# A change to a kernel

A Trainium2 kernel in raw Bass. Each change is traced through the code before it is run; then its result is given, and at the end why.

## The inputs

From the reference program:

~~~python
kernel_name = 'mk_seq_postln_d1_jaxref_r4_d4c86f'
_drawn_inputs = setup_inputs
def setup_inputs(seed: int=0):
    np.random.seed(seed)
    _w = jnp.asarray
    def _L0_attn_setup():
        import jax, jax.numpy as jnp
        import numpy as np
        B, T, D = (2, 512, 1024)
        H = 32
        HKV = 1
        HD = D // H
        key = jax.random.key(seed)
        ks = jax.random.split(key, 9)
        s = lambda fan_in: 1.0 / np.sqrt(fan_in)
        return {'x': jax.random.normal(ks[0], (B, T, D), dtype=jnp.float32), 'wq_w': jax.random.normal(ks[1], (H * HD, D), dtype=jnp.float32) * s(D), 'wq_b': jax.random.normal(ks[2], (H * HD,), dtype=jnp.float32) * 0.02, 'wk_w': jax.random.normal(ks[3], (HKV * HD, D), dtype=jnp.float32) * s(D), 'wk_b': jax.random.normal(ks[4], (HKV * HD,), dtype=jnp.float32) * 0.02, 'wv_w': jax.random.normal(ks[5], (HKV * HD, D), dtype=jnp.float32) * s(D), 'wv_b': jax.random.normal(ks[6], (HKV * HD,), dtype=jnp.float32) * 0.02, 'wo_w': jax.random.normal(ks[7], (D, H * HD), dtype=jnp.float32) * s(H * HD), 'wo_b': jax.random.normal(ks[8], (D,), dtype=jnp.float32) * 0.02}
    _L0_attn_in = _L0_attn_setup()
    def _L0_ffn_setup():
        import jax, jax.numpy as jnp
        import numpy as np
        FP8_MAX = 448.0
        EPS = 1e-12
        key = jax.random.key(seed)
        kx, kw = jax.random.split(key)
        x = jax.random.normal(kx, (8, 512, 1024), dtype=jnp.float32)
        weight = jax.random.normal(kw, (1024, 1024), dtype=jnp.float32) * 0.02
        return {'x': x, 'weight': weight}
    _L0_ffn_in = _L0_ffn_setup()
    _d = {'L0_attn_x': _L0_attn_in['x'], 'L0_attn_wq_w': _L0_attn_in['wq_w'], 'L0_attn_wq_b': _L0_attn_in['wq_b'], 'L0_attn_wk_w': _L0_attn_in['wk_w'], 'L0_attn_wk_b': _L0_attn_in['wk_b'], 'L0_attn_wv_w': _L0_attn_in['wv_w'], 'L0_attn_wv_b': _L0_attn_in['wv_b'], 'L0_attn_wo_w': _L0_attn_in['wo_w'], 'L0_attn_wo_b': _L0_attn_in['wo_b'], 'L0_ffn_weight': _L0_ffn_in['weight']}
    _x0 = _d['L0_attn_x']
    _d['L0_attn_x'] = jax.random.normal(jax.random.fold_in(jax.random.key(seed), 1), (2, 2048, 1024), dtype=_x0.dtype)
    del _x0
    return _d
def setup_inputs(seed=0):
    import zlib
    import numpy as np
    out = dict(_drawn_inputs(seed))
    spreads = {}
    factors = {'L0_attn_wq_b': 31.818, 'L0_attn_wk_b': 64.0, 'L0_attn_wo_b': 3.015}
    for name, (base, spread) in spreads.items():
        noise = np.random.default_rng([zlib.crc32(name.encode()), seed]).standard_normal(out[name].shape)
        drawn = base * np.exp(spread * noise) if base else spread * noise
        out[name] = jnp.asarray(drawn.astype(out[name].dtype))
    for name, factor in factors.items():
        out[name] = (out[name] * factor).astype(out[name].dtype)
    return out
~~~

## The kernel

This version passes the check below. Parts that the changes do not touch are left out, as marked.

~~~python
from contextlib import ExitStack
import concourse.bass as bass
from concourse import mybir
F32 = mybir.dt.float32
F32R = mybir.dt.float32r
BF16 = mybir.dt.bfloat16
I32 = mybir.dt.int32
ALU = mybir.AluOpType
ACT = mybir.ActivationFunctionType
AX = mybir.AxisListType
RMAX = bass.bass_isa.ReduceOp.max
P = 128
FP8_MAX = 448.0
# ... lines 14 to 17 left out
def build(nc, x_t, x, w_qkv, b_qkv, w_o, b_o, w_f, out, B, T, H):
    D = x.shape[1]
    HD = D // H
    KT = D // P
    NB = 512
    TB = B * T // NB
    JB = T // NB
    QT = NB // P
    TT = T // P
    TILES = B * TT
    HG = P // HD
    G = H // HG
    MT = G + 1
    NH = D // 512
    SR = 3 * HD
    SM = SR + 2
    SCALE = float(HD) ** -0.5
    SAFE_NORMS = (EXP_SAFE / SCALE) ** 2
    SLOTS = QT
    REPS = HD // HG
    FIXED = 4 + HG
    LN = 7
    LN2 = 6
    assert KT == B * G // 2
# ... lines 42 to 49 stand in the diff
    x_tiles = x.rearrange("(n p) d -> n p d", p=P)
    out_tiles = out.rearrange("(n p) d -> n p d", p=P)
    ctx = ExitStack()
    def sem(name):
        return ctx.enter_context(nc.semaphore(name))
    with ctx:
        def sb(name, shape, dt=F32, stack=ctx):
            return stack.enter_context(nc.sbuf_tensor(name, shape, dt))
        ident = sb("ident", [P, P])
        ident_bf = sb("ident_bf", [P, P], BF16)
        mask_bf = sb("mask_bf", [P, P], BF16)
        amax_x = sb("amax_x", [P, TILES])
        amax_w = sb("amax_w", [P, KT])
# ... lines 63 to 68 stand in the diff
            xt_raw = sb("xt_raw", [P, KT, NB], F32, s)
            xt_hi = sb("xt_hi", [P, 2, KT, NB], F32R, s)
            xt_lo0 = sb("xt_lo0", [P, KT, NB], F32R, s)
            with ExitStack() as s_stage:
                w_stage = sb("w_stage", [P, 2, KT, P], F32, s_stage)
            xt_lo1 = sb("xt_lo1", [P, KT, NB], F32R, s)
            kv = sb("kv", [P, TB, NB], F32, s)
            bias = sb("bias", [P, MT], F32, s)
            head_sum = sb("head_sum", [P, P], F32R, s)
            raw = sb("raw", [P, 2, NB], F32, s)
            sq = sb("sq", [P, 2, NB], F32R, s)
# ... lines 80 to 91 stand in the diff
        with ExitStack() as s:
            wo_hi = sb("wo_hi", [P, KT, D], F32R, s)
            bo = sb("bo", [P, D], F32, s)
# ... lines 95 to 110 stand in the diff
                end_res = sb("end_res", [P, QT, D], F32, s_end)
# ... lines 112 to 125 stand in the diff
            wf_lo = sb("wf_lo", [P, KT, D], F32R, s)
            s.enter_context(nc.sbuf_tensor("res_place", [P, D], F32))
            wf = sb("wf", [P, KT, D], F32, s)
            x1 = sb("x1", [P, 4, D], F32, s)
            x_sim = sb("x_sim", [P, 2, D], F32, s)
            xs_hi = sb("xs_hi", [P, 2, KT, P], F32R, s)
            xs_lo = sb("xs_lo", [P, 2, KT, P], F32R, s)
            y2 = sb("y2", [P, 2, D], F32, s)
            stats2 = sb("stats2", [P, 2, NH, 6], F32, s)
            moments2 = sb("moments2", [P, 2, 4], F32, s)
        bank = ctx.enter_context(nc.psum_tensor("bank", [P, 8, 512], F32))
        Y_BANK, DEN_BANK, KV_BANK = 7, 6, 6
# ... lines 138 to 147 left out
        qkv_done = sem("qkv_done")
# ... lines 149 to 151 left out
        norm_read = sem("norm_read")
        hi_cut = sem("hi_cut")
        lo_cut = sem("lo_cut")
# ... lines 155 to 161 stand in the diff
        k_sq = sem("k_sq")
# ... lines 163 to 174 stand in the diff
        m_turned = sem("m_turned")
        m_hi_cut, m_lo_cut = sem("m_hi_cut"), sem("m_lo_cut")
        m_sent = sem("m_sent")
        attend_go = sem("attend_go")
        wo_in = [sem(f"wo_in{i}") for i in range(4)]
# ... lines 180 to 186 stand in the diff
        masked = sem("masked")
        pv_done = sem("pv_done")
        acc_done = sem("acc_done")
        den_done = sem("den_done")
        den_read = sem("den_read")
        spread_done = sem("spread_done")
# ... lines 193 to 199 left out
        end_in = [sem(f"end_in{t}") for t in range(QT)]
        res_ready = sem("res_ready")
        ln1 = sem("ln1")
        x1_sent = sem("x1_sent")
        end_sent = sem("end_sent")
        piece_in = sem("piece_in")
        piece_clip = sem("piece_clip")
        piece_sent = sem("piece_sent")
# ... lines 208 to 221 left out
        SEQ_GROUPS = JB * G
        def key_tiles(j):
            return QT * (j + 1)
        def group(b, j, gp, r):
            return b * SEQ_GROUPS + (j * G + r) + gp * 2
# ... lines 227 to 229 left out
        def projected(b, j, gp):
            return b * TT + (j - 1) * QT + gp
        def stored_alone(b, j, gp):
            return b * (TT - QT) + (j - 1) * QT + gp
        def first_query(j, t):
            return P * max(0, t - QT * j)
        def pairs_of_groups(eng, b, body):
            for j in range(JB):
                first, last = int(j == 0), int(j == JB - 1)
# ... lines 239 to 250 left out
        def wait_apart(eng, semaphore, value):
            eng.wait_ge(semaphore, value)
            eng.sem_inc(passed, 1)
        def one(ap):
            return ap.rearrange("p a n -> p (a n)")
# ... lines 256 to 259 left out
        def _(sp):
# ... lines 261 to 270 left out
            for m in range(1, MT):
                load_w(m)
            sp.dma_start(wf_tile[:], w_f[:, 0]).then_inc(wf_tile_in, 16)
            with sp.Fori(1, TB) as tb:
                for half in range(2):
                    k = slice(half * KT // 2, (half + 1) * KT // 2)
                    sp.wait_ge(xt_cut, tb * 2 + (half + 1))
                    sp.dma_start(xt_raw[:, k], x_t[bass.ds(tb, 1), :, k].rearrange("a p k n -> p (a k) n")).then_inc(xt_in, 16)
                    wait_apart(sp, xt_in, tb * 32 + 16 * (half + 1))
                sp.wait_ge(wf_tile_read, tb + 1)
                sp.dma_start(wf_tile[:], one(w_f[:, bass.ds(tb, 1)])).then_inc(wf_tile_in, 16)
# ... lines 282 to 290 stand in the diff
            sp.sem_inc(project_over, 1)
            needed = sp.value_load(flag[0:1, 0:1], min_val=0, max_val=1)
# ... lines 293 to 302 stand in the diff
                            head = bass.ds(hp * 2 + r, 1)
                            sp.wait_ge(m_turned, n + 1)
                            for rows, src in ((0, q_hi_m), (HD, q_lo_m), (2 * HD, q_hi_m)):
                                sp.dma_start(q_m[rows:rows + HD, r].bitcast(F32).rearrange("p (t n) -> p t n", n=NB),
# ... lines 307 to 328 stand in the diff
                        sp.wait_ge(piece_sent, piece * 16 + 16)
                        sp.dma_start(wf_piece[:], one(w_f[:, bass.ds(piece, 1)])).then_inc(piece_in, 16)
                    if j > 0:
                        tile = projected(b, j, gp)
                        sp.wait_ge(x1_sent, stored_alone(b, j, gp) * 16 + 16)
# ... lines 334 to 342 stand in the diff
                    if j > 0:
                        sp.wait_ge(ln1, tile * LN + (LN + 6))
                        sp.dma_start(x1_d[bass.ds(tile, 1)].rearrange("a p d -> p (a d)"), res[:]).then_inc(x1_sent, 16)
                pairs_of_groups(sp, b, body)
                for t in range(QT):
                    tile = projected(b, JB, t)
                    if t == 0:
                        sp.wait_ge(pv_done, (b + 1) * SEQ_STEPS + SLOTS)
                        sp.wait_ge(acc_done, (b + 1) * SEQ_STEPS + SLOTS)
                    sp.dma_start(end_res[:, t], x_tiles[bass.ds(tile, 1)].rearrange("a p d -> p (a d)")).then_inc(end_in[t], 16)
            sp.wait_ge(den_done, B * SEQ_GROUPS + 2)
            sp.wait_ge(piece_sent, 16 * (KT + 1))
            for k in range(KT):
                sp.dma_start(wf[:, k], wf_sim_d[:, k]).then_inc(wf_in[k], 16)
            sp.wait_ge(x1_sent, 16 * (TILES - B * QT + 1))
            for r in range(4):
                sp.dma_start(x1[:, r], x1_d[r]).then_inc(x1_in[r], 16)
            sp.wait_ge(end_sent, 16 * QT * (B + 1))
            with sp.Fori(1, TILES // 4) as i:
                for r in range(4):
                    sp.wait_ge(f_read, i * 4 + r + 1)
                    sp.dma_start(x1[:, r], x1_d[bass.ds(i * 4 + r, 1)].rearrange("a p d -> p (a d)")).then_inc(x1_in[r], 16)
# ... lines 365 to 367 left out
        def _(pool):
            pool.sem_inc(xt_cut, 2)
            nc.gpsimd.memset(ident[:], 0.0).then_inc(consts, 1)
            nc.gpsimd.memset(mask_bf[:], 0.0).then_inc(consts, 1)
# ... lines 372 to 375 left out
            nc.gpsimd.affine_select(out=ident[:], in_=ident[:], compare_op=ALU.not_equal, fill=1.0,
                                    base=0, pattern=[[-1, P]], channel_multiplier=1).then_inc(consts, 1)
            nc.gpsimd.affine_select(out=mask_bf[:], in_=mask_bf[:], compare_op=ALU.is_ge, fill=MASKED,
                                    base=0, pattern=[[-1, P]], channel_multiplier=1).then_inc(consts, 1)
            for h in range(HG):
                pool.wait_ge(consts, 7 + h)
# ... lines 382 to 387 stand in the diff
                wait_apart(pool, done, before + (NH + 2))
                nc.gpsimd.tensor_tensor(moments[:, 2:3], moments[:, 1:2], exponent[:], ALU.pow).then_inc(done, 1)
            def cut_x(i, r):
                tb = i * 2 + r
                wait_apart(pool, qkv_done, tb * MT + MT)
                if r == 1:
                    pool.wait_ge(w_cut, MT)
                for half in range(2):
                    k = slice(half * KT // 2, (half + 1) * KT // 2)
# ... lines 397 to 400 left out
                    nc.gpsimd.tensor_tensor(xt_lo[r][:, k], xt_raw[:, k], xt_hi[:, r, k].bitcast(F32), ALU.subtract).then_inc(xt_cut, 1)
            cut_x(0, 1)
            with pool.Fori(1, TB // 2) as i:
                for r in range(2):
                    cut_x(i, r)
# ... lines 406 to 428 stand in the diff
                    if j > 0:
                        tile = projected(b, j, gp)
                        wait_apart(pool, att_hi_cut, tile + 1)
                        heads = att[:, (j - 1) % 2 * G:(j - 1) % 2 * G + G, bass.ds(gp * P, P)]
                        nc.gpsimd.tensor_tensor(att_lo[:], heads, att_hi[:].bitcast(F32), ALU.subtract).then_inc(att_cut, 1)
                    for r in range(2):
                        n, s0 = group(b, j, gp, r), step(b, j, gp, r)
                        for i in range(QT):
                            t = QT * j + i
                            off = first_query(j, t)
                            wait_apart(pool, p_done, s0 * 2 + (2 * t + 4))
                            tri = prob[:, t % SLOTS, :, off:off + P]
                            nc.gpsimd.affine_select(out=tri, in_=tri, compare_op=ALU.is_ge, fill=0.0, base=0,
                                                    pattern=[[0, HG], [1, P]], channel_multiplier=-1).then_inc(masked, 1)
                        if j > 0 and r == 0:
                            pool.wait_ge(res_in, stored_alone(b, j, gp) * 16 + 16)
                            nc.gpsimd.tensor_tensor(res[:], res[:], bo[:], ALU.add).then_inc(res_ready, 1)
# ... lines 446 to 448 left out
                for t in range(QT):
                    tile = projected(b, JB, t)
                    pool.wait_ge(att_hi_cut, tile + 1)
                    heads = att[:, (JB - 1) % 2 * G:(JB - 1) % 2 * G + G, t * P:(t + 1) * P]
# ... lines 453 to 480 left out
        def _(act):
# ... lines 482 to 499 left out
            def send(tb, m):
                act.wait_ge(lo_cut, tb * G + (m + 3))
                rows = slice(m * P, (m + 1) * P)
                act.dma_start(q_hi_d[bass.ds(tb, 1), rows].rearrange("a p n -> p (a n)"), part_hi[:, m % 2].bitcast(F32)).then_inc(part_sent[m % 2], 16)
                act.dma_start(q_lo_d[bass.ds(tb, 1), rows].rearrange("a p n -> p (a n)"), part_lo[:, m % 2].bitcast(F32)).then_inc(part_sent[m % 2], 16)
            def add_bias(tb, m, at):
                act.wait_ge(qkv_done, tb * MT + (at + 1 + 2 * MT))
                if m == G:
                    nc.scalar.activation(one(kv[:, bass.ds(tb, 1)]), bank[:, KV_BANK], ACT.Identity, bias=bias[:, m:m + 1]).then_inc(raw_ready, 1)
                else:
                    u = tb * G + m
                    act.wait_ge(lo_cut, u + 1)
                    nc.scalar.activation(raw[:, m % 2], bank[:, m % 2], ACT.Identity, bias=bias[:, m:m + 1]).then_inc(raw_ready, 1)
                    act.wait_ge(norm_done, u + 1)
                    nc.scalar.activation(sq[:, m % 2], bank[:, m % 2], ACT.Square, bias=bias[:, m:m + 1]).then_inc(sq_ready, 1)
            with act.Fori(0, TB - 1) as tb:
                for m in range(MT):
                    add_bias(tb, m, m)
                    if m >= 1:
                        send(tb, m - 1)
            def square_keys(tb):
                act.wait_ge(centred, tb // JB + 1)
# ... lines 522 to 532 stand in the diff
                if m >= 1:
                    send(TB - 1, m - 1)
# ... lines 535 to 547 stand in the diff
            act.wait_ge(qkv_done, (TB + 2) * MT)
            act.dma_start(bo[:], b_o).then_inc(bo_in, 16)
            for k in range(4):
                upper_wo(k)
            for k in range(4, KT):
                act.wait_ge(wo_cut, k - 3)
# ... lines 554 to 558 left out
            with act.If(needed == 1):
                act.sem_inc(m_sent, 32 * JB)
                with act.Fori(0, B) as b:
                    with act.Fori(0, H) as h:
                        act.wait_ge(m_lo_cut, b * H + h + 2)
# ... lines 564 to 567 left out
            with act.Fori(0, B) as b:
                act.wait_ge(end_sent, b * (16 * QT) + 16 * QT)
                act.wait_ge(ln1, b * (TT * LN) + LN)
                def body(j, gp, first, last):
                    for r in range(2):
                        s0 = step(b, j, gp, r)
                        for t in range(key_tiles(j)):
                            off = first_query(j, t)
                            act.wait_ge(pv_done, s0 + (t + 1))
                            act.wait_ge(acc_done, s0 + (t + 1))
                            for p in range(2):
                                act.wait_ge(s_done, s0 * 2 + (2 * t + p + 2))
                                nc.scalar.activation(prob[:, t % SLOTS, 2 * p:2 * p + 2, off:NB], bank[:, 2 * p:2 * p + 2, off:NB],
                                                     ACT.Exp, scale=SCALE).then_inc(p_done, 1)
                            if t == 1 and not (first and r == 0):
                                act.wait_ge(pv_done, s0 + SLOTS)
                                nc.scalar.activation(group_before(j, gp, r), bank[:, 4 + (1 - r)], ACT.Copy).then_inc(pv_moved, 1)
                            if j > 0 and r == 0 and t == key_tiles(j) // 2 - 1:
                                act.wait_ge(att_ready, b * SEQ_GROUPS + (j * G + 2))
                                act.wait_ge(y_done, projected(b, j, gp) * 2 + 4)
                                heads = att[:, (j - 1) % 2 * G:(j - 1) % 2 * G + G, bass.ds(gp * P, P)]
                                nc.scalar.activation(att_hi[:], heads, ACT.Copy).then_inc(att_hi_cut, 1)
                pairs_of_groups(act, b, body)
                act.wait_ge(pv_done, (b + 1) * SEQ_STEPS + SLOTS)
                nc.scalar.activation(att[:, (JB - 1) % 2 * G + G - 1], bank[:, 5], ACT.Copy).then_inc(pv_moved, 1)
                def end_store(t):
                    tile = projected(b, JB, t)
                    act.wait_ge(ln1, tile * LN + (LN + 6))
                    act.dma_start(x1_d[bass.ds(tile, 1)].rearrange("a p d -> p (a d)"), end_res[:, t]).then_inc(end_sent, 16)
                for t in range(QT):
                    act.wait_ge(att_ready, b * SEQ_GROUPS + (SEQ_GROUPS + 2))
                    act.wait_ge(y_done, projected(b, JB, t) * 2 + 2)
                    heads = att[:, (JB - 1) % 2 * G:(JB - 1) % 2 * G + G, t * P:(t + 1) * P]
                    nc.scalar.activation(end_hi[:, t % 2], heads, ACT.Copy).then_inc(att_hi_cut, 1)
# ... lines 602 to 628 left out
        def _(dve):
# ... lines 630 to 661 left out
            def cut_queries(tb, m, at):
# ... lines 663 to 670 left out
                if m == 1:
                    dve.wait_ge(wf_tile_in, tb * 16 + 16)
                    nc.vector.tensor_reduce(amax_w[:, bass.ds(tb, 1)], wf_tile[:], AX.X, ALU.max, apply_absolute_value=True).then_inc(wf_tile_read, 1)
            def sum_keys(tb, at):
                dve.wait_ge(raw_ready, tb * MT + (at + 3))
                nc.vector.reduce_sum(centre_part[0:SR, bass.ds(tb, 1)], one(kv[0:SR, bass.ds(tb, 1)]), AX.X).then_inc(k_summed, 1)
# ... lines 677 to 681 left out
            def centre_keys(b):
                keys = kv[0:SR, b * JB:(b + 1) * JB]
                dve.wait_ge(k_summed, TB + 2 * b)
                nc.vector.reduce_sum(centre[0:SR, b:b + 1], centre_part[0:SR, b * JB:(b + 1) * JB], AX.X).then_inc(k_summed, 1)
                dve.wait_ge(k_summed, TB + 2 * b + 1)
                nc.vector.tensor_scalar(centre[0:SR, b:b + 1], centre[0:SR, b:b + 1], 1.0 / T, None, ALU.mult).then_inc(k_summed, 1)
                dve.wait_ge(k_summed, TB + 2 * b + 2)
# ... lines 689 to 696 stand in the diff
            sum_keys(TB - 1, 0)
            for m in range(G):
                cut_queries(TB - 1, m, m + 1)
                if m < 2:
                    centre_keys(m)
                if m == 2:
                    dve.wait_ge(v_turned, 1)
                    nc.vector.tensor_copy(v_t[:].rearrange("p t q d -> p (t q d)"), bank[:, 4:6].rearrange("p a n -> p (a n)")).then_inc(v_copied, 1)
# ... lines 705 to 712 left out
            nc.vector.memset(small[:, 0:3], 0.0).then_inc(bound_steps, 1)
# ... lines 714 to 763 left out
            with dve.Fori(0, B) as b:
                def body(j, gp, first, last):
                    for r in range(2):
# ... lines 767 to 769 left out
                        for t in range(NT):
                            off = first_query(j, t)
                            if t >= 1:
                                dve.wait_ge(p_done, s0 * 2 + (2 * t + 4))
                                if t >= QT * j:
                                    dve.wait_ge(masked, n * QT + (t - QT * j + 1))
                                new = prob[:, t % SLOTS, :, off:NB]
                                if t == 1:
                                    if off > 0:
                                        nc.vector.tensor_copy(acc[:, r, :, 0:off], prob[:, 0, :, 0:off])
                                    nc.vector.tensor_tensor(acc[:, r, :, off:NB], prob[:, 0, :, off:NB], new, ALU.add).then_inc(acc_done, 2)
                                else:
                                    dve.wait_ge(acc_done, s0 + (t + SLOTS))
                                    nc.vector.tensor_tensor(acc[:, r, :, off:NB], acc[:, r, :, off:NB], new, ALU.add).then_inc(acc_done, 1)
                            if t == 2 and not (first and r == 0):
                                invert(n - 1)
                            if t == 3 and not (first and r == 0):
                                normalise_group(n - 1, group_before(j, gp, r))
                            if j == 0 and r == 0 and t == 2:
                                piece = b * (G // 2) + gp
                                dve.wait_ge(piece_in, piece * 16 + 16)
                                nc.vector.tensor_scalar(wf_piece[:], wf_piece[:], small[:, 15:16], FP8_MAX, ALU.mult, ALU.min).then_inc(piece_clip, 1)
                                dve.wait_ge(piece_clip, piece * 2 + 1)
                                nc.vector.tensor_scalar(wf_piece[:], wf_piece[:], -FP8_MAX, None, ALU.max).then_inc(piece_clip, 1)
                            if j > 0:
                                tile = projected(b, j, gp)
                                if r == 1 and t == 1:
                                    add_residual(res[:], tile, 0, Y_BANK)
                                if r == 1 and t == min(NT // 2 + 4, NT - 1):
                                    add_residual(res[:], tile, 1, Y_BANK)
                                    dve.wait_ge(y_read, tile * 2 + 4)
                                    moments_of(res[:], stats[:, 0], moments[:, 0], ln1, tile * LN + LN)
                                if r == 1 and t == NT - 1:
                                    normalise(res[:], moments[:, 0], ln1, tile * LN + LN)
                                    largest(res[:], tile)
                pairs_of_groups(dve, b, body)
                invert(b * SEQ_GROUPS + (SEQ_GROUPS - 1))
                normalise_group(b * SEQ_GROUPS + (SEQ_GROUPS - 1), att[:, (JB - 1) % 2 * G + G - 1])
# ... lines 808 to 871 left out
        def _(pe):
# ... lines 873 to 886 left out
            def project(tb, r, m):
# ... lines 888 to 892 left out
                dst = bank[:, m % 2 if m < G else KV_BANK]
                for k in range(KT):
                    if k % (KT // 2) == 0:
                        pe.wait_ge(xt_cut, tb * 2 + (2 + k // (KT // 2) + 1))
                    for a, c in THREE:
                        last = nc.tensor.matmul(dst, (w_hi, w_lo)[a][:, m, k], (xt_hi[:, r], xt_lo[r])[c][:, k],
# ... lines 899 to 909 left out
            def turn_values():
                pe.wait_ge(raw_ready, (TB - 1) * MT + 3)
                for tt in range(TILES):
                    tb, q = tt // QT, tt % QT
                    last = nc.tensor.transpose(bank[:, 4 + tt // (TILES // 2), tt % (TILES // 2) * HD:(tt % (TILES // 2) + 1) * HD],
                                               kv[SR:P, tb, q * P:(q + 1) * P], ident[SR:P, SR:P])
                last.then_inc(v_turned, 1)
            def key_norm(tb):
# ... lines 918 to 920 left out
                nc.tensor.matmul(bank[:, 6 + tb % 2], head_sum[0:HD, :], k_square[0:HD, tb % 2], start=True, stop=True).then_inc(k_norm_done, 1)
# ... lines 922 to 932 left out
            pe.wait_ge(flag_ready, 1)
            needed = pe.value_load(flag[0:1, 0:1], min_val=0, max_val=1)
# ... lines 935 to 941 stand in the diff
                            pe.wait_ge(m_q_in[r], b * (48 * H // 2) + hp * 48 + 48)
                            for q in range(TT):
                                pe.wait_ge(m_s_read, n * TT + (q + 1))
                                if q == 0:
                                    pe.wait_ge(m_lo_cut, n + 1)
                                queries = q_m[:, r, q * P:(q + 1) * P]
                                for c in range(q // 4 + 1):
# ... lines 949 to 961 stand in the diff
                for i in range(len(todo) * part // parts, len(todo) * (part + 1) // parts):
                    k, a, c = todo[i]
                    last = nc.tensor.matmul(bank[:, y_bank], (hi, lo)[a][:, k], (wo_hi, wo_lo)[c][:, k, cols],
# ... lines 965 to 977 stand in the diff
                    for h in range(HG):
                        for c in range(QT):
                            last = nc.tensor.matmul(bank[c * HD:(c + 1) * HD, DEN_BANK, 0:P], head_col[:, h], acc[:, r, h, c * P:(c + 1) * P],
                                                    start=(h == 0), stop=(h == HG - 1), skip_group_check=True)
                    last.then_inc(den_done, 1)
                def spread_out(n):
                    pe.wait_ge(den_read, n + 1)
# ... lines 985 to 991 stand in the diff
                    NT = key_tiles(j)
                    for r in range(2):
                        n, s0 = group(b, j, gp, r), step(b, j, gp, r)
                        for t in range(NT):
                            if t + 1 < NT:
                                scores(s0, j, r, t + 1)
                            elif not (last_pair and r == 1):
                                pe.wait_ge(q_in, n * 64 + 128)
                                scores(s0 + NT, 0, 1 - r, 0)
                            off = first_query(j, t)
                            if t == 0:
                                pe.wait_ge(pv_moved, n + 1)
                            pe.wait_ge(p_done, s0 * 2 + (2 * t + 4))
# ... lines 1005 to 1011 stand in the diff
                                pe.wait_ge(acc_done, s0 + SLOTS)
                                denominators(n - 1, 1 - r)
                            if t == 3 and not (first and r == 0):
                                spread_out(n - 1)
                            if j > 0 and t in (window := projection_steps(j, r)):
                                if t == window[0]:
                                    tile = projected(b, j, gp)
                                    pe.wait_ge(wo_cut, KT)
                                    pe.wait_ge(att_cut, tile + 1)
                                    pe.wait_ge(y_read, tile * 2 + (r + 2))
                                half_projection(att_hi, att_lo, r, Y_BANK, t - window[0], len(window))
                pairs_of_groups(pe, b, body)
                pe.wait_ge(acc_done, (b + 1) * SEQ_STEPS + SLOTS)
# ... lines 1025 to 1036 left out
            def turn(r, n):
                pe.wait_ge(sim_ready, n * 2 + 2)
                pe.wait_ge(t_lo, n + 1)
                for k in range(KT):
                    last = nc.tensor.transpose(bank[:, 2 * (r % 2) + k // 4, (k % 4) * P:(k % 4 + 1) * P], x_sim[:, r % 2, k * P:(k + 1) * P], ident[:])
                last.then_inc(t_done, 1)
            def product(r, n):
                pe.wait_ge(t_lo, n + 3)
                pe.wait_ge(f_read, n + 3)
                for h in range(NH):
                    cols = slice(h * 512, (h + 1) * 512)
                    for k in range(KT):
                        pe.wait_ge(wf_cut, k + 1)
                        for a, c in THREE:
                            last = nc.tensor.matmul(bank[:, 4 + 2 * (r % 2) + h], (xs_hi, xs_lo)[a][:, r % 2, k], (wf_hi, wf_lo)[c][:, k, cols],
# ... lines 1052 to 1066 left out
def kernel(L0_attn_x, L0_attn_wq_w, L0_attn_wq_b, L0_attn_wk_w, L0_attn_wk_b, L0_attn_wv_w, L0_attn_wv_b,
# ... lines 1068 to 1072 left out
    B, T, D = x.shape
# ... lines 1074 to 1077 left out
    blocks = flat.reshape(-1, 512, kt, P).transpose(0, 3, 2, 1)
# ... lines 1079 to 1095 left out
~~~

## The check

Each version is built for the chip and then run in the instruction-level simulator with its race detector on. The run must end, and the outputs must be finite and agree with the reference within bounds. A version can fail by a data race, a semaphore race, a deadlock, NaN or inf, wrong values, a read of memory that it has not written, or a refusal by the build. The simulator fills memory that was never written with NaN and refuses most reads of bytes that still belong to an earlier tile.

## Change 1, to the kernel above

~~~diff
--- before.py
+++ after.py
@@ -42,8 +42,6 @@
     assert HG == 4 and NH == 2 and TB == KT and G == 2 * QT and JB % 2 == 0 and TILES % 4 == 0
     q_hi_d = nc.dram_tensor("q_hi_d", (TB, H * HD, NB), F32).ap()
     q_lo_d = nc.dram_tensor("q_lo_d", (TB, H * HD, NB), F32).ap()
-    k_st_d = nc.dram_tensor("k_st_d", (TB, SR, NB), F32).ap()
-    v_d = nc.dram_tensor("v_d", (TB, P, QT, HD), F32).ap()
     max_d = nc.dram_tensor("max_d", (2, TB, H, NB), F32).ap()
     wf_sim_d = nc.dram_tensor("wf_sim_d", (P, KT, D), F32).ap()
     x1_d = nc.dram_tensor("x1_d", (TILES, P, D), F32).ap()
@@ -63,6 +61,9 @@
         small = sb("small", [P, 32])
         exponent = sb("exponent", [P, 1])
         flag = sb("flag", [P, 1], I32)
+        v_t = sb("v_t", [P, TB, QT, HD])
+        head_col = sb("head_col", [P, HG, HD])
+        spread = sb("spread", [P, QT, P])
         with ExitStack() as s:
             w_hi = sb("w_hi", [P, MT, KT, P], F32R, s)
             w_lo = sb("w_lo", [P, MT, KT, P], F32R, s)
@@ -80,12 +81,10 @@
             part_hi = sb("part_hi", [P, 2, NB], F32R, s)
             part_lo = sb("part_lo", [P, 2, NB], F32R, s)
             wf_tile = sb("wf_tile", [P, D], F32, s)
-            v_t = sb("v_t", [P, TB, QT, HD], F32, s)
             norms = sb("norms", [P, TB, MT], F32, s)
             centre = sb("centre", [P, B], F32, s)
             centre_part = sb("centre_part", [P, TB], F32, s)
             zeros = sb("zeros", [P, NB], F32, s)
-            k_top = sb("k_top", [P, 2, NB], F32R, s)
             k_square = sb("k_square", [P, 2, NB], F32R, s)
             xt_lo = (xt_lo0, xt_lo1)
             wo_stage = xt_raw[:].rearrange("p (s a) n -> p s (a n)", s=4)
@@ -95,16 +94,20 @@
             wo_lo = sb("wo_lo", [P, KT, D], F32R, s)
             res = sb("res", [P, D], F32, s)
             acc = sb("acc", [P, 2, HG, NB], F32, s)
+            q_st = sb("q_st", [SM, 2, HG, NB], F32R, s)
+            r_den = sb("r_den", [P, P], F32, s)
+            wf_piece = sb("wf_piece", [P, D], F32, s)
+            att_hi = sb("att_hi", [P, KT, P], F32R, s)
+            att_lo = sb("att_lo", [P, KT, P], F32R, s)
+            stats = sb("stats", [P, 2, NH, 6], F32, s)
+            moments = sb("moments", [P, 2, 4], F32, s)
+            s.enter_context(nc.sbuf_tensor("xt_hi_rest", [P, 4 * D - (3 * D + P + 2 * NH * 6 + 8)], F32))
+            keys = sb("keys", [SM, TB, NB], F32R, s)
             with ExitStack() as s_maxima:
                 q_m = sb("q_m", [SR, 2, T], F32R, s_maxima)
-                k_m = sb("k_m", [SR, T], F32R, s_maxima)
                 row_max = sb("row_max", [P, TT], F32, s_maxima)
                 max_hi = sb("max_hi", [TT, P], F32R, s_maxima)
                 max_lo = sb("max_lo", [TT, P], F32R, s_maxima)
-            k_st = sb("k_st", [SM, T], F32R, s)
-            v_sb = sb("v_sb", [P, TT, HD], F32, s)
-            q_st = sb("q_st", [SM, 2, HG, NB], F32R, s)
-            att = sb("att", [P, 2 * G, NB], F32, s)
             with ExitStack() as s_prob:
                 prob = sb("prob", [P, SLOTS, HG, NB], F32, s_prob)
             with ExitStack() as s_end:
@@ -112,14 +115,7 @@
                 end_hi = sb("end_hi", [P, 2, KT, P], F32R, s_end)
                 end_lo = sb("end_lo", [P, 2, KT, P], F32R, s_end)
             s.enter_context(nc.sbuf_tensor("prob_place", [P, SLOTS, HG, NB], F32))
-            head_col = sb("head_col", [P, HG, HD], F32, s)
-            spread = sb("spread", [P, QT, P], F32, s)
-            r_den = sb("r_den", [P, P], F32, s)
-            wf_piece = sb("wf_piece", [P, D], F32, s)
-            att_hi = sb("att_hi", [P, KT, P], F32R, s)
-            att_lo = sb("att_lo", [P, KT, P], F32R, s)
-            stats = sb("stats", [P, 2, NH, 6], F32, s)
-            moments = sb("moments", [P, 2, 4], F32, s)
+            att = sb("att", [P, 2 * G, NB], F32, s)
         with ExitStack() as s:
             wf_hi = sb("wf_hi", [P, KT, D], F32R, s)
             s.enter_context(nc.sbuf_tensor("bo_place", [P, D], F32))
@@ -155,7 +151,6 @@
         part_sent = [sem("part_sent0"), sem("part_sent1")]
         k_summed = sem("k_summed")
         centred = sem("centred")
-        k_top_cut = sem("k_top_cut")
         k_hi_cut = sem("k_hi_cut")
         k_lo_cut = sem("k_lo_cut")
         v_copied = sem("v_copied")
@@ -163,12 +158,10 @@
         k_norm_done = sem("k_norm_done")
         k_norm_read = sem("k_norm_read")
         v_turned = sem("v_turned")
-        kv_sent = sem("kv_sent")
         bound_steps = sem("bound_steps")
         bound_all = sem("bound_all")
         flag_ready = sem("flag_ready")
         project_over = sem("project_over")
-        m_k_in = sem("m_k_in")
         m_q_in = [sem("m_q_in0"), sem("m_q_in1")]
         m_s_done = sem("m_s_done")
         m_s_read = sem("m_s_read")
@@ -180,7 +173,6 @@
         wo_hi_cut, wo_cut = sem("wo_hi_cut"), sem("wo_cut")
         bo_in = sem("bo_in")
         fixed = sem("fixed")
-        kv_in = sem("kv_in")
         q_in = sem("q_in")
         s_done = sem("s_done")
         p_done = sem("p_done")
@@ -282,9 +274,21 @@
             sp.wait_ge(xt_cut, 2 * TB + 2)
             for k in range(4):
                 sp.dma_start(wo_stage[:, k], w_o[:, k]).then_inc(wo_in[k], 16)
+            q_hi_h = q_hi_d.rearrange("t (h p) n -> (t h) p n", p=HD)
+            q_lo_h = q_lo_d.rearrange("t (h p) n -> (t h) p n", p=HD)
+            max_h = max_d.rearrange("c t h n -> c (t h) n")
+            def load_queries(n, slot):
+                heads = bass.ds(n * HG, HG)
+                sp.dma_start(q_st[0:HD, slot].bitcast(F32), q_hi_h[heads].rearrange("h p n -> p h n")).then_inc(q_in, 16)
+                sp.dma_start(q_st[HD:2 * HD, slot].bitcast(F32), q_lo_h[heads].rearrange("h p n -> p h n")).then_inc(q_in, 16)
+                sp.dma_start(q_st[2 * HD:SR, slot].bitcast(F32), q_hi_h[heads].rearrange("h p n -> p h n")).then_inc(q_in, 16)
+            def load_maxima(n, slot):
+                sp.dma_start(q_st[SR:SM, slot].bitcast(F32), max_h[:, bass.ds(n * HG, HG)]).then_inc(q_in, 16)
+                wait_apart(sp, q_in, n * 64 + 64)
             for s in part_sent:
-                sp.wait_ge(s, 32 * (TB * G // 2 + 1))
-            sp.wait_ge(kv_sent, 16 * (B + 1))
+                sp.wait_ge(s, 32 * (G // 2 + 1))
+            sp.wait_ge(qkv_done, (TB + 1) * MT)
+            load_queries(0, 0)
             sp.wait_ge(zeros_sent, 32 * H * TB // P)
             sp.wait_ge(flag_ready, 1)
             sp.wait_ge(qkv_done, (TB + 2) * MT)
@@ -293,10 +297,10 @@
             with sp.If(needed == 1):
                 q_hi_m = q_hi_d.rearrange("t (h p) n -> h p t n", p=HD)
                 q_lo_m = q_lo_d.rearrange("t (h p) n -> h p t n", p=HD)
+                for s in part_sent:
+                    sp.wait_ge(s, 32 * (TB * G // 2 + 1))
                 with sp.Fori(0, B) as b:
                     blocks = bass.ds(b * JB, JB)
-                    sp.wait_ge(m_turned, b * H + 2)
-                    sp.dma_start(k_m[:].bitcast(F32).rearrange("r (t n) -> r t n", n=NB), k_st_d[blocks].rearrange("t r n -> r t n")).then_inc(m_k_in, 16)
                     with sp.Fori(0, H // 2) as hp:
                         for r in range(2):
                             n = b * H + r + hp * 2
@@ -307,22 +311,8 @@
                                              src[head, :, blocks].rearrange("a p t n -> (a p) t n")).then_inc(m_q_in[r], 16)
                 sp.wait_ge(m_sent, 32 * JB * (B * H + 1))
             sp.sem_inc(attend_go, 1)
-            q_hi_h = q_hi_d.rearrange("t (h p) n -> (t h) p n", p=HD)
-            q_lo_h = q_lo_d.rearrange("t (h p) n -> (t h) p n", p=HD)
-            max_h = max_d.rearrange("c t h n -> c (t h) n")
-            def load_q(n, slot):
-                heads = bass.ds(n * HG, HG)
-                sp.dma_start(q_st[0:HD, slot].bitcast(F32), q_hi_h[heads].rearrange("h p n -> p h n")).then_inc(q_in, 16)
-                sp.dma_start(q_st[HD:2 * HD, slot].bitcast(F32), q_lo_h[heads].rearrange("h p n -> p h n")).then_inc(q_in, 16)
-                sp.dma_start(q_st[2 * HD:SR, slot].bitcast(F32), q_hi_h[heads].rearrange("h p n -> p h n")).then_inc(q_in, 16)
-                sp.dma_start(q_st[SR:SM, slot].bitcast(F32), max_h[:, heads]).then_inc(q_in, 16)
-                wait_apart(sp, q_in, n * 64 + 64)
-            with sp.Fori(0, B) as b:
-                sp.wait_ge(den_done, b * SEQ_GROUPS + 2)
-                blocks = bass.ds(b * JB, JB)
-                sp.dma_start(k_st[0:SR].bitcast(F32).rearrange("r (t n) -> r t n", n=NB), k_st_d[blocks].rearrange("t r n -> r t n")).then_inc(kv_in, 16)
-                sp.dma_start(v_sb[:].rearrange("p (t q) d -> p t (q d)", q=QT), v_d[blocks].rearrange("t p q d -> p t (q d)")).then_inc(kv_in, 16)
-                load_q(b * SEQ_GROUPS, 0)
+            load_maxima(0, 0)
+            for b in range(B):
                 def body(j, gp, first, last):
                     if j == 0:
                         piece = b * (G // 2) + gp
@@ -334,9 +324,13 @@
                         sp.wait_ge(ln1, tile * LN + LN)
                         sp.dma_start(res[:], x_tiles[bass.ds(tile, 1)].rearrange("a p d -> p (a d)")).then_inc(res_in, 16)
                     for r in range(2):
-                        if not (last and r == 1):
+                        if not (b == B - 1 and last and r == 1):
                             sp.wait_ge(s_done, step(b, j, gp, r) * 2 + 1)
-                            load_q(group(b, j, gp, r) + 1, 1 - r)
+                            load_queries(group(b, j, gp, r) + 1, 1 - r)
+                            load_maxima(group(b, j, gp, r) + 1, 1 - r)
+                        if b == 0 and first and r == 0:
+                            for s in part_sent:
+                                sp.wait_ge(s, 32 * (TB * G // 2 + 1))
                         if j == 0 and r == 0:
                             sp.wait_ge(piece_clip, piece * 2 + 2)
                             sp.dma_start(one(wf_sim_d[:, bass.ds(piece, 1)]), wf_piece[:]).then_inc(piece_sent, 16)
@@ -382,6 +376,13 @@
                 nc.gpsimd.memset(head_sum[h * HD:(h + 1) * HD, h * HD:(h + 1) * HD].bitcast(F32), 1.0).then_inc(consts, 1)
             pool.wait_ge(consts, 7 + HG)
             nc.gpsimd.tensor_copy(ident_bf[:], ident[:]).then_inc(consts, 1)
+            nc.gpsimd.memset(head_col[:], 0.0).then_inc(fixed, 1)
+            nc.gpsimd.memset(spread[:], 0.0).then_inc(fixed, 1)
+            pool.wait_ge(fixed, 2)
+            for h in range(HG):
+                nc.gpsimd.memset(head_col[:, h, h * REPS:(h + 1) * REPS], 1.0).then_inc(fixed, 1)
+            nc.gpsimd.affine_select(out=spread[:].rearrange("p c (h d) -> p (c h) d", d=HD), in_=spread[:].rearrange("p c (h d) -> p (c h) d", d=HD),
+                                    compare_op=ALU.not_equal, fill=1.0, base=0, pattern=[[-REPS, QT * HG], [0, HD]], channel_multiplier=1).then_inc(fixed, 1)
             def inverse_deviation(moments, done, before):
                 wait_apart(pool, done, before + (NH + 1))
                 nc.gpsimd.tensor_scalar(moments[:, 1:2], moments[:, 1:2], LN_EPS, None, ALU.add).then_inc(done, 1)
@@ -406,23 +407,12 @@
             for pair in range(TB // 2):
                 blocks = slice(2 * pair, 2 * pair + 2)
                 pool.wait_ge(k_sq, 2 * pair + 2)
-                if pair >= 1:
-                    pool.wait_ge(k_lo_cut, pair)
-                nc.gpsimd.tensor_copy(k_top[2 * HD:SR], kv[2 * HD:SR, blocks]).then_inc(k_top_cut, 1)
-                nc.gpsimd.tensor_copy(kv[0:2 * HD, blocks].bitcast(F32R), kv[0:2 * HD, blocks]).then_inc(k_hi_cut, 1)
+                nc.gpsimd.tensor_copy(keys[0:SR, blocks], kv[0:SR, blocks]).then_inc(k_hi_cut, 1)
+            nc.gpsimd.memset(keys[SR:SM].bitcast(F32), -1.0).then_inc(fixed, 1)
+            pool.wait_ge(fixed, FIXED)
             pool.wait_ge(bound_steps, 4)
             nc.gpsimd.partition_all_reduce(small[:, 3:6], small[:, 0:3], P, RMAX).then_inc(bound_all, 1)
             pool.wait_ge(attend_go, 1)
-            nc.gpsimd.memset(k_st[SR:SM].bitcast(F32), -1.0).then_inc(fixed, 1)
-            pool.wait_ge(fixed, 1)
-            nc.gpsimd.memset(head_col[:], 0.0).then_inc(fixed, 1)
-            nc.gpsimd.memset(spread[:], 0.0).then_inc(fixed, 1)
-            pool.wait_ge(fixed, 3)
-            for h in range(HG):
-                nc.gpsimd.memset(head_col[:, h, h * REPS:(h + 1) * REPS], 1.0).then_inc(fixed, 1)
-            nc.gpsimd.affine_select(out=spread[:].rearrange("p c (h d) -> p (c h) d", d=HD), in_=spread[:].rearrange("p c (h d) -> p (c h) d", d=HD),
-                                    compare_op=ALU.not_equal, fill=1.0, base=0, pattern=[[-REPS, QT * HG], [0, HD]], channel_multiplier=1).then_inc(fixed, 1)
-            pool.wait_ge(fixed, FIXED)
             pool.wait_ge(bo_in, 16)
             with pool.Fori(0, B) as b:
                 def body(j, gp, first, last):
@@ -522,11 +512,6 @@
                 if tb >= 2:
                     act.wait_ge(k_norm_done, tb - 1)
                 nc.scalar.activation(k_square[0:HD, tb % 2], kv[0:HD, tb], ACT.Square).then_inc(k_sq, 1)
-            def send_keys(b):
-                act.wait_ge(k_hi_cut, JB // 2 * (b + 1))
-                act.wait_ge(k_lo_cut, JB // 2 * (b + 1))
-                blocks = slice(b * JB, (b + 1) * JB)
-                act.dma_start(k_st_d[blocks].rearrange("t r n -> r t n"), kv[0:SR, blocks]).then_inc(kv_sent, 16)
             add_bias(TB - 1, G, 0)
             for m in range(G):
                 add_bias(TB - 1, m, m + 1)
@@ -535,13 +520,7 @@
                 if 2 <= m < 6:
                     square_keys(2 * m - 4)
                     square_keys(2 * m - 3)
-                if m == 3:
-                    act.wait_ge(v_copied, 1)
-                    act.dma_start(v_d.rearrange("t p q d -> p t (q d)"), v_t[:].rearrange("p t q d -> p t (q d)")).then_inc(kv_sent, 16)
-                if m == 6:
-                    send_keys(0)
             send(TB - 1, G - 1)
-            send_keys(1)
             def upper_wo(k):
                 act.wait_ge(wo_in[k % 4], 16 * (k // 4 + 1))
                 nc.scalar.activation(wo_hi[:, k], wo_stage[:, k % 4], ACT.Copy).then_inc(wo_hi_cut, 1)
@@ -689,8 +668,8 @@
                 nc.vector.tensor_scalar(keys, keys, centre[0:SR, b:b + 1], None, ALU.subtract).then_inc(centred, 1)
             def lower_keys(pair):
                 blocks = slice(2 * pair, 2 * pair + 2)
-                dve.wait_ge(k_top_cut, pair + 1)
-                nc.vector.tensor_tensor(kv[2 * HD:SR, blocks].bitcast(F32R), kv[2 * HD:SR, blocks], k_top[2 * HD:SR].bitcast(F32), ALU.subtract).then_inc(k_lo_cut, 1)
+                dve.wait_ge(k_hi_cut, pair + 1)
+                nc.vector.tensor_tensor(keys[2 * HD:SR, blocks], kv[2 * HD:SR, blocks], keys[2 * HD:SR, blocks].bitcast(F32), ALU.subtract).then_inc(k_lo_cut, 1)
             def key_norm(tb):
                 dve.wait_ge(k_norm_done, tb + 1)
                 nc.vector.reduce_max(norms[:, tb, G:MT], bank[:, 6 + tb % 2], AX.X).then_inc(k_norm_read, 1)
@@ -935,7 +914,6 @@
             with pe.If(needed == 1):
                 pe.sem_inc(m_turned, 2)
                 with pe.Fori(0, B) as b:
-                    wait_apart(pe, m_k_in, b * 16 + 16)
                     with pe.Fori(0, H // 2) as hp:
                         for r in range(2):
                             n = b * H + r + hp * 2
@@ -949,13 +927,15 @@
                                     own = c == q // 4
                                     width = (q % 4 + 1) * P if own else 512
                                     dst = bank[:, 4 * (q % 2) + c]
-                                    nc.tensor.matmul(dst[:, 0:width], queries, k_m[:, c * 512:c * 512 + width], start=True, stop=not own)
+                                    nc.tensor.matmul(dst[:, 0:width], queries, one(keys[0:SR, bass.ds(b * JB + c, 1), 0:width]), start=True, stop=not own)
                                     if own:
                                         last = nc.tensor.matmul(dst[:, width - P:width], ident_bf[:], mask_bf[:], start=False, stop=True)
                                 last.then_inc(m_s_done, 1)
                             pe.wait_ge(m_s_read, n * TT + (TT + 2))
                             nc.tensor.transpose(bank[0:TT, 0, 0:P], row_max[:], ident[:]).then_inc(m_turned, 1)
             pe.wait_ge(fixed, FIXED)
+            pe.wait_ge(k_lo_cut, TB // 2)
+            pe.wait_ge(v_copied, 1)
             def half_projection(hi, lo, half, y_bank, part, parts):
                 todo = [(k, a, c) for k in range(KT) for a, c in THREE]
                 cols = slice(half * 512, (half + 1) * 512)
@@ -965,13 +945,13 @@
                                             start=(i == 0), stop=(i == len(todo) - 1), skip_group_check=True)
                 if part == parts - 1:
                     last.then_inc(y_done, 1)
-            with pe.Fori(0, B) as b:
+            for b in range(B):
                 def scores(s0, j, slot, t):
                     off = first_query(j, t)
                     for p in range(2):
                         pe.wait_ge(p_done, s0 * 2 + (2 * t + p + 1))
                         for h in (2 * p, 2 * p + 1):
-                            last = nc.tensor.matmul(bank[:, h, off:NB], k_st[:, t * P:(t + 1) * P], q_st[:, slot, h, off:NB], start=True, stop=True)
+                            last = nc.tensor.matmul(bank[:, h, off:NB], keys[:, b * JB + t // QT, t % QT * P:(t % QT + 1) * P], q_st[:, slot, h, off:NB], start=True, stop=True)
                         last.then_inc(s_done, 1)
                 def denominators(n, r):
                     pe.wait_ge(att_ready, n + 2)
@@ -985,7 +965,6 @@
                     for c in range(QT):
                         last = nc.tensor.matmul(bank[:, DEN_BANK, c * P:(c + 1) * P], spread[:, c], r_den[:], start=True, stop=True)
                     last.then_inc(spread_done, 1)
-                wait_apart(pe, kv_in, b * 32 + 32)
                 pe.wait_ge(q_in, b * (SEQ_GROUPS * 64) + 64)
                 scores(b * SEQ_STEPS, 0, 0, 0)
                 def body(j, gp, first, last_pair):
@@ -1005,7 +984,7 @@
                             if t >= QT * j:
                                 pe.wait_ge(masked, n * QT + (t - QT * j + 1))
                             for h in range(HG):
-                                last = nc.tensor.matmul(bank[h * HD:(h + 1) * HD, 4 + r, off:NB], v_sb[:, t], prob[:, t % SLOTS, h, off:NB],
+                                last = nc.tensor.matmul(bank[h * HD:(h + 1) * HD, 4 + r, off:NB], v_t[:, b * JB + t // QT, t % QT], prob[:, t % SLOTS, h, off:NB],
                                                         start=(t == 0), stop=(t == NT - 1), skip_group_check=True)
                             last.then_inc(pv_done, 1)
                             if t == 1 and not (first and r == 0):
~~~

### Trace

1. Hunks in order.
- `k_st_d` and `v_d` leave DRAM.
- `v_t`, `head_col`, `spread` become permanent SBUF tensors.
- First phase: `v_t` and `k_top` leave.
- Second phase: `q_st`, `r_den`, `wf_piece`, `att_hi`, `att_lo`, `stats`, `moments`, a filler and `keys` follow `acc`; `k_m`, `k_st`, `v_sb` go; `att` moves last.
- Semaphores `k_top_cut`, `kv_sent`, `m_k_in`, `kv_in` go.
- SP: `load_q` is split, group 0's queries load early, and the full `part_sent` wait moves. SP's attention loop becomes a Python loop.
- Pool: constants are built earlier, and keys are copied into `keys`.
- ACT: key and value sends go. DVE: `lower_keys` writes `keys`. PE: reads `keys` and `v_t`, and gains waits on `k_lo_cut` and `v_copied`.

2. Sizes: KT=8, MT=9, NB=512, TB=8, G=8, JB=4, TT=16. Phase one, bytes from its base: w_hi 0, w_lo 36864, xt_raw 73728, xt_hi 90112, xt_lo0 122880, xt_lo1 139264, kv 155648 to 172032, then bias, head_sum, raw, sq, part_hi, part_lo, wf_tile, norms, centre, centre_part, zeros, k_square: 36+512+16384+4096+288+8+32+2048+4096, ending 199532 before any padding to 32 bytes.

3. Phase two after the change: wo_hi 0, bo 32768, wo_lo 36864, res 69632, acc 73728, q_st 90112, r_den 106496, wf_piece 107008, att_hi 111104, att_lo 115200, stats 119296, moments 119392, filler 119424 (864 floats) to 122880, keys to 139264, prob to 172032, att to 204800. Permanent tensors: 512+256+256+128+32+128+4+4 = 1320, plus 4096+512+2048 = 7976. The total is 212776, against about 208 KiB. Padding `exponent` and `flag` to 32 bytes gives 212832. It fits on these sums, though narrowly.

4. Is `keys` (over xt_lo0) written too early? Pool first waits `k_sq`, which follows centring of the last K block. Block 6 was the last user of xt_lo0, and block 7 uses slot 1. PE projects block 7's K after block 6, so that chain passes through `raw_ready`. No clash.

5. Is the early `load_queries(0, 0)` safe? q_st lies on xt_hi slot 0. `add_bias` waits `tb * MT + (at + 1 + 2 * MT)`, so qkv_done begins at 18. The wait is for (8+1)*9 = 81, meaning 63 real increments, which are blocks 0 to 6. Block 7 reads xt_hi slot 1. For DRAM, each part_sent begins at 32 and block 0 adds 4*32 per slot, reaching the awaited 160. Group 0 lies wholly in block 0. Group 1 also reads block 0, and the full wait follows before group 2. These counts close.

6. Constants: `fixed` gets 2 memsets, 4 head_col memsets, 1 affine_select and 1 keys memset, 8 in all; FIXED = 4+4 = 8. keys[SR:SM] is partitions 96 and 97, a legal quadrant start. PE waits FIXED, `k_lo_cut` 4 and `v_copied` 1 before attention reads. For the maxima branch, the lines ordering `lower_keys` before `flag_ready` are left out.

7. `row_max`, `max_hi` and `max_lo` begin at 155648, on kv. DVE's `lower_keys` waits `k_hi_cut`, so Pool's kv copies precede it, and each of those waited `k_sq`. DVE's own later order is in left-out lines. Nothing printed shows a fault.

8. att now lies over bias, raw, part_hi and the rest. Slots 0 and 1 reach no part_hi bytes (part_hi starts at 180800, inside slot 4). Group 4 comes after SP's full part_sent wait, through q_in. Closed.

9. Phase three is unchanged text over changed neighbours: wf_hi 0, bo_place 32768, wf_lo 36864, res_place 69632, wf 73728, x1 106496 to 122880, x_sim 122880. So wf lies exactly on acc and q_st, and x1 exactly on r_den, wf_piece, att_hi, att_lo, stats, moments and filler. x1[:, 0] covers r_den; x1[:, 3] (118784 to 122880) covers stats and moments.

10. Is the wf load safe? SP waits `den_done, B * SEQ_GROUPS + 2` = 66. The `fixed` part is 2, since the old code waited for 2 before group 0. Value 66 thus needs the 64th `denominators`, the last reader of acc, and the last scores precede it on PE, where matmuls complete in order. Safe.

11. Is the x1 load safe? The waits are those, piece_sent, and `x1_sent, 16 * (TILES - B * QT + 1)` = 400: the 24 tiles stored from `res` plus the starting 16. The wait on `end_sent` comes after the four `sp.dma_start(x1[:, r], x1_d[r])`. Tile 24's `res` store follows `ln1` within the last body, so it covers att_hi, att_lo and moments[:, 0] for the in-loop tiles only.

12. What uses those bytes later? After the last body, DVE runs `invert(b * SEQ_GROUPS + (SEQ_GROUPS - 1))` for group 63. It can begin only after den_done for that group, the very increment that frees SP. Then `spread_out(n)` waits `den_read, n + 1` and its matmul takes `r_den[:]` as moving operand. The body of `invert` is left out, but r_den is the printed operand that PE reads after it.

13. Does any SP wait cover that read? SP's preceding block waits pv_done and acc_done for end_res, which count steps before den_done. None names spread_done, den_read, att_ready or end_sent. So with den_done at 66, SP may issue the x1[:, 0] DMA into 106496 while PE's last spread still has to read r_den at 106496 to 107008. Eight wf DMAs issued first give time, not order; the Trainium skill's page on DMA says only a completion semaphore orders.

14. Was this harmless before? Old phase two put k_st at 90112, v_sb 98304, q_st 100352, att 116736. x1 then hit q_st's tail and att slots 0 to 2, while the end stage reads slots 8 to 15. r_den lay near 184832, outside x1. The relocation creates the conflict. The end stage's statistics are in left-out lines; two-slot `stats` and `moments` raise the same question for x1[:, 3], but the verdict does not need it.

15. Weighing: the space sum fits and the key path closes. The x1[:, 0] load against group 63's r_den accesses has no ordering on any schedule, and it is met in the tail of the run. If timing let the load win, wrong values could also follow, but the race detector should report first. The forecast is a data race on SBUF between SP's x1 preload and the last group's r_den.

Verdict before the run: it fails with a data race (chance of passing: 7 in 100).

### Result

The version failed with a data race.

~~~text
RaceCondition: Single-core race (core 0)
WRITE(x1) without proper synchronization with prior op READ(r_den) which is PE instruction #9576, but this WRITE is only synchronized with PE instructions through #9572. The current op is SDMA packets on HWDGE queue of SP (qSPDynamicHW) engines 0,1,2,3,4,5,6,7,8,9,10,11,12,13,14,15 (#374 on engine 0).
Prior Instruction I-13215 :  PE Matmult out=[dt.float32@bank_set+3456:[[4096, 128], [1, 128]]] in=[dt.float32@r_den_set:[[128, 128], [1, 128]], dt.float32@spread_set+384:[[512, 128], [1, 128]]] start_tensor_calc=True stop_tensor_calc=True tile_size=(128, 128) tile_position=(0, 0)  update:S[spread_done]++1
Current Instruction I-1006 :  SP DMACopy wait:S[x1_sent]>=400 out=[dt.float32@x1_set:[[4096, 128], [1, 1024]]] in=[dt.float32@x1_d_set:[[1024, 128], [1, 1024]]] queue=qSPDynamicHW mode=Copy oob_is_err=True cce_op=AluOpType.bypass single_packet=False ant_dge_precooked=True  update:S[x1_in0]+=16
~~~

## Trying a fix

Step 13 found this: x1[:, 0] waits `x1_sent` >= 400, ordered through PE #9572, while `spread_out` reads `r_den` at #9576. Step 14's stats question covers x1[:, 3]. `end_sent` at 192 closes both, and shields end_res beneath `xs_lo` and `y2`; `att_ready` would close only r_den.

~~~diff
--- before.py
+++ after.py
@@ -350,7 +350,7 @@
                 sp.dma_start(wf[:, k], wf_sim_d[:, k]).then_inc(wf_in[k], 16)
             sp.wait_ge(x1_sent, 16 * (TILES - B * QT + 1))
+            sp.wait_ge(end_sent, 16 * QT * (B + 1))
             for r in range(4):
                 sp.dma_start(x1[:, r], x1_d[r]).then_inc(x1_in[r], 16)
-            sp.wait_ge(end_sent, 16 * QT * (B + 1))
             with sp.Fori(1, TILES // 4) as i:
                 for r in range(4):
~~~

`end_sent` starts at 64 and gains 64 per sequence, so 192 means every end store landed. Each of the last sequence's follows `ln1`, whose DVE work comes after group 63's normalisation and thus its spread, and after the tile's moments. Those stores use `end_res`, not x1, so the earlier wait should not deadlock. The main risk is another overlap of the new layout in the last phase, likely in left-out lines and hidden until now; most of that phase hangs on `x1_in`. Chance of passing: 86 in 100.

The patched version passed the check.

The run confirms that the fault is gone in the simulator; the patched version was not run on a chip. The wait cures the `r_den` race, but gives more order than that pair needs: all four `x1` loads now lose their overlap with the last end stage. Its need for `x1[:, 3]` rests on left-out lines. The maxima branch's reads of `keys` precede PE's `k_lo_cut` wait, and their order is not printed.

## Why change 1 failed

A write to bytes that PE reads must be synchronised with the completion of that read, and the count of an earlier step on the same engine does not give it. `denominators` raises `den_done`, and `spread_out` then issues four more matmuls with `r_den[:]`. Before the change `r_den` lay outside `x1`, so that address was the protection.

On a chip the DMA page of the Trainium skill leaves ordering to semaphores, and none orders this pair before the patch, so the hazard is real. The eight `wf` loads ahead of it make damage by this pair rare in practice, which is likely but not run.

The trace in hindsight. The forecast of the trace was right. Steps 12 and 13 decided it.

Step 11 has one false phrase, "Tile 24's `res` store follows `ln1` within the last body". The last body stores tile 16 + 8 + 3 = 27, which is the 24th store. The finding does not depend on it. Step 4 is also wrong that the first `k_sq` wait "follows centring of the last K block": `square_keys(0)` waits for `centred` 1, which is batch 0's centring. That centring waits for `k_summed` to reach `TB`, so it follows the last K block's sum, and step 4's conclusion stands.

Step 12's start of `invert`, step 7's DVE order and step 14's question on `stats` and `moments` rested on left-out lines. The patched version holds the `x1` loads until the end stores have landed, which covers that question too. The failing run settles only the `r_den` pair.

To carry over. When a buffer moves to bytes that a later phase's tile reuses, find its last reader, here the spread matmul after `den_done`, and check that the later load's wait covers that reader's own completion rather than only an earlier step's.
